# A change to a kernel

A Trainium2 kernel in raw Bass. Each change is traced through the code before it is run; then its result is given, and at the end why.

## The inputs

From the reference program:

~~~python
kernel_name = 'mk_gnn_ffn_d1_gnn_r8_0d09bc'
_drawn_inputs = setup_inputs
def setup_inputs(seed: int=0):
    np.random.seed(seed)
    _w = jnp.asarray
    def _rec_inputs():
        import jax
        import jax.numpy as jnp
        _gk = jax.random.key(seed)
        x = -0.000125 + 0.9999 * jax.random.normal(jax.random.fold_in(_gk, 1), (8192, 512), jnp.float32)
        src = jax.random.randint(jax.random.fold_in(_gk, 2), (131072,), 0, 8192, jnp.int32)
        dst = jax.random.randint(jax.random.fold_in(_gk, 3), (131072,), 0, 8192, jnp.int32)
        _o = jnp.argsort(dst, stable=True)
        src = src[_o]
        dst = dst[_o]
        edge_weight = jax.random.uniform(jax.random.fold_in(_gk, 12), (131072,), jnp.float32, 0.0, 0.999998)
        return (x, src, dst, edge_weight)
    x, src, dst, edge_weight = _rec_inputs()
    def _L0_gnn_setup():
        import jax, jax.numpy as jnp
        import numpy as np
        N_NODES = 8192
        N_EDGES = 65536
        FEAT_DIM = 512
        EMBED_DIM = 512
        key = jax.random.key(seed)
        k1, k2, k3, k4, k5 = jax.random.split(key, 5)
        x = jax.random.normal(k1, (N_NODES, FEAT_DIM), dtype=jnp.float32)
        limit = float(np.sqrt(6.0 / (EMBED_DIM + FEAT_DIM)))
        weight = jax.random.uniform(k2, (EMBED_DIM, FEAT_DIM), dtype=jnp.float32, minval=-limit, maxval=limit)
        row = jax.random.randint(k3, (N_EDGES,), 0, N_NODES, dtype=jnp.int64)
        col = jax.random.randint(k4, (N_EDGES,), 0, N_NODES, dtype=jnp.int64)
        vals = jax.random.uniform(k5, (N_EDGES,), dtype=jnp.float32)
        return {'x': x, 'weight': weight, 'row': row, 'col': col, 'vals': vals}
    _L0_gnn_all = _L0_gnn_setup()
    _L0_gnn_in = {k: v for k, v in _L0_gnn_all.items() if k in ('weight',)}
    del _L0_gnn_all
    def _L0_ffn_setup():
        import jax, jax.numpy as jnp
        import numpy as np
        MARK_AX = 0
        OP_MUL = 1
        OPCODE_BASE = 2
        ALU_LO, ALU_HI = (64, 80)
        AX_CARRY_LO, AX_CARRY_HI = (96, 112)
        OUTPUT_LO, OUTPUT_HI = (128, 144)
        NIB_A, NIB_B, RESULT, OP_START = (0, 1, 2, 3)
        GE_DIM = 160
        N_POS = 8
        N_LAYERS = 7
        OPCODE = 27
        def _decode_nibble(x16):
            return jnp.argmax(x16 > 0.5, axis=-1).astype(x16.dtype)
        key = jax.random.key(seed)
        k1, k2, k3 = jax.random.split(key, 3)
        x_bd = jax.random.uniform(k1, (4, 1024, 512), dtype=jnp.float32)
        W = jax.random.normal(k2, (N_LAYERS, GE_DIM, GE_DIM), dtype=jnp.float32) * 0.05
        b = jax.random.normal(k3, (N_LAYERS, GE_DIM), dtype=jnp.float32) * 0.01
        return {'x_bd': x_bd, 'W': W, 'b': b}
    _L0_ffn_all = _L0_ffn_setup()
    _L0_ffn_in = {k: v for k, v in _L0_ffn_all.items() if k in ('W', 'b')}
    del _L0_ffn_all
    return {'x': x, 'src': src, 'dst': dst, 'edge_weight': edge_weight, 'L0_gnn_weight': _L0_gnn_in['weight'], 'L0_ffn_W': _L0_ffn_in['W'], 'L0_ffn_b': _L0_ffn_in['b']}
def setup_inputs(seed=0):
    import zlib
    import numpy as np
    out = dict(_drawn_inputs(seed))
    spreads = {}
    factors = {}
    for name, (base, spread) in spreads.items():
        noise = np.random.default_rng([zlib.crc32(name.encode()), seed]).standard_normal(out[name].shape)
        drawn = base * np.exp(spread * noise) if base else spread * noise
        out[name] = jnp.asarray(drawn.astype(out[name].dtype))
    for name, factor in factors.items():
        out[name] = (out[name] * factor).astype(out[name].dtype)
    return out
~~~

## The kernel

This version passes the check below. Parts that the changes do not touch are left out, as marked.

~~~python
from contextlib import ExitStack
from itertools import chain, islice
import concourse.bass as bass
from concourse import mybir
F32 = mybir.dt.float32
I32 = mybir.dt.int32
I16 = mybir.dt.int16
BF16 = mybir.dt.bfloat16
ALU = mybir.AluOpType
ACT = mybir.ActivationFunctionType
AX_X = mybir.AxisListType.X
def gnn_ffn(nc, x, src, dst, edge_weight, gnn_w, ffn_w, ffn_b, x_blocks, out):
    P = 128
    N, D = x.shape
    E = src.shape[0]
    T = N // P
    KD = D // P
    PARTS = 4
    NC = E // (P * PARTS)
    NS = NC + T - 1
    NSP = NC + T
    AHEAD = 8
    MORE = 2 * AHEAD
# ... lines 24 to 31 stand in the diff
    XS = 8
    FILLED = 36
    SR = 8
    AGG = 4
# ... lines 36 to 40 left out
    LAST_STEPS = 64
    L, G = ffn_w.shape[0], ffn_w.shape[1]
    GH = G // 2
# ... lines 44 to 46 left out
    QT = T // QUARTERS
    GS = 216
    PASSES = -(-QT * P // GS)
    HOT_TILES = [(h * QT, QT) for h in range(QUARTERS - 1)] + [(T - QT, QT // 2), (T - QT // 2, QT // 2)]
    PIECES = 7
# ... lines 52 to 58 left out
    MAGIC = float(3 << 22)
    assert N == 1 << KEY and 1 << QB == NC * P and NC + T < D and T == 64 and 32 * PARTS <= P
    def sort_slots():
        yield "pack", 0, 0
        for k in range(1, QB + 1):
            if k > 7:
                yield "turn", k, 0
                for _ in range(TURN_SLOTS):
                    yield "rest", k, 0
                yield "turned", k, 0
            if k <= 7:
                yield "flip", k, 0
            for j in reversed(range(min(k, 7) if k <= 7 else 7, k) if k > 7 else range(k)):
                yield "keys", k, j
                yield "weights", k, j
            if 7 < k < QB:
                yield "turn", k, 1
                for _ in range(TURN_SLOTS):
                    yield "rest", k, 1
                yield "turned", k, 1
                for j in reversed(range(7)):
# ... lines 80 to 105 stand in the diff
                if g and vector > end - 12.0 and not is_open:
                    head = at
                    break
                if what in ON_TENSOR:
                    while n < KD * T - 2 and tensor + of_block / 2 < vector:
                        tensor, n = tensor + of_block, n + 1
                    behind.append((n, g, what))
                    vector = max(vector, tensor) + back
                    tensor = max(vector - back, tensor) + turn
                    is_open = True
                elif what != "rest":
                    is_open = False
                vector += vector_times.get(what, 0.0)
                if what == "weights" and flips_behind(k, j):
                    vector += 0.25
                inverts.append(0)
                while b < LOADS and (vector > start + (b * LT + 1.7) * tile or what in ON_TENSOR and b <= n // (KD * LT)):
# ... lines 123 to 125 left out
    LAST = (PARTS - 1) * NS
# ... lines 127 to 134 left out
    assert FIRST_HOTS + QT // 2 < FIRST_PACK
    BEHIND_BLOCK, INVERTS, HEAD = plan()
    def slots_with_steps():
        left = [(g, slot) for g in range(1, PARTS) for slot in SORT_SLOTS[HEAD if g == 1 else 0:]]
        def share(what):
            return {"keys": 1.0, "weights": 0.9, "turned": 0.9, "flip": 0.4, "rest": 0.5}.get(what, 0.7)
        found = [0] * (PARTS * NS)
        for part in range(1, PARTS):
            shares = [share(what) for g, (what, _, _) in left if g == part]
            first, end = max(0, (part - 1) * NS - LAST_STEPS), part * NS - LAST_STEPS
            room, at = (end - first) / sum(shares), 0.0
# ... lines 146 to 150 left out
    with ctx:
        def sb(name, shape, dt=F32):
            return ctx.enter_context(nc.sbuf_tensor(name, shape, dt))
        def sem(name):
            return ctx.enter_context(nc.semaphore(name))
        h_dram = nc.dram_tensor("h_rows", [N, D], F32, kind="Internal").ap()
        EARLY = 2 * LH * 2 * GP + 4 * GP + 4 * 2 * GS
# ... lines 158 to 166 stand in the diff
        region = rows[:, T * D:T * D + REGION]
        summed_dram = nc.dram_tensor("summed_rows", [(T - KEPT) * P, D], F32, kind="Internal").ap()
        def carver(start, end):
            at = [start]
            def carve(n, dt=F32):
                at[0] += n
                assert at[0] <= end, (at[0], end)
                v = region[:, at[0] - n:at[0]]
                return v if dt == F32 else v.bitcast(dt)
            return carve
        all_xT = region[:, AT_S - XS * D:AT_S]
        xT = all_xT.rearrange("p (s k n) -> p s k n", s=XS, k=KD)
        w_load = all_xT[:, (XS - KD) * D:XS * D].rearrange("p (k f) -> p k f", k=KD)
        carve = carver(AT_S, AT_IOTA)
# ... lines 181 to 184 left out
        wide_ring = rows[:, KEPT * D:T * D + AT_S].rearrange("p (s f) -> p s f", s=WIDE)
        ring = region[:, 0:AT_S].rearrange("p (s f) -> p s f", s=RING)
        def ring_of(g):
            return (wide_ring, WIDE) if g < STAGED_PARTS else (ring, RING)
        spread = region[:, AT_S:AT_EARLY].rearrange("p (s n) -> p s n", s=SR)
        carve = carver(AT_EARLY, AT_IOTA)
# ... lines 191 to 197 left out
        summed_out = act_area[:, 0:OUTS * D].rearrange("p (s f) -> p s f", s=OUTS)
        act_f = act_area[0:GP, :].rearrange("p (b h n) -> p b h n", b=2, h=2)
        first_hot = act_area.bitcast(BF16).rearrange("p (t n) -> p t n", t=QT)
# ... lines 201 to 215 stand in the diff
        tile_end = carve(T).bitcast(I32)
        carve = carver(0, AT_EARLY)
        two_hots = carve(QT * GS).bitcast(BF16).rearrange("p (s t n) -> p s t n", s=2, t=QT)
# ... lines 219 to 221 left out
        f_both_i = carve(3 * QT, I32).rearrange("p (s t) -> p s t", s=3)
        f_pair = carve(2 * QT).rearrange("p (t s) -> p t s", t=QT)
        f_res = carve(4 * GS)[0:1, :].rearrange("p (s n) -> p s n", s=2)
        answer = carve(GS // 2)[0:1, :].bitcast(BF16)
        carve = carver(AT_SORT, AT_TAB)
# ... lines 227 to 233 stand in the diff
        f_top = carve(QT * 4).rearrange("p (t g) -> p t g", t=QT)
        f_val = carve(QT * 4).rearrange("p (t g) -> p t g", t=QT)
        marked = carve(T)
# ... lines 237 to 247 left out
        active = carve(QUARTERS * PASSES, I32)[0:1, :].rearrange("p (h n) -> p h n", h=QUARTERS)
        more = carve(1, I32)[0:1, :]
        ones_b = carve(P // 2)[0:1, :].bitcast(BF16)
        iota_p = sb("iota_p", [P, P])
        ident = sb("ident", [P, P])
# ... lines 253 to 259 stand in the diff
        signs = sb("signs", [P, 8])
        top_f = sb("top_f", [P, NC // P])
        top_i = sb("top_i", [P, NC // P], I32)
        far_one = sb("far_one", [1, 1])
        far_i = sb("far_i", [1, 1], I32)
        m_col = sb("m_col", [T, 1])
        last_col = sb("last_col", [T, 1])
        w_sum = sb("w_sum", [P, 2 * KD])
        eps = sb("eps", [P, 1])
        x_sum = sb("x_sum", [P, T])
        x_sq = sb("x_sq", [P, T])
        x_neg = sb("x_neg", [P, T])
        x_sd = sb("x_sd", [P, T])
        x_rstd = sb("x_rstd", [P, T])
        all_sum, all_sq = x_sum, x_sq
        neg_mean = sb("neg_mean", [P, 1])
        rev = sb("rev", [P, 64])
        bias = sb("bias", [GP, 2, L - 1])
        fw_out = sb("fw_out", [GP, 2])
        b_out = sb("b_out", [1, 1])
        psum = ctx.enter_context(nc.psum_tensor("psum", [P, 8 * D], F32))
        banks = psum[:, 0:AGG * D].rearrange("p (t f) -> p t f", t=AGG)
# ... lines 282 to 287 stand in the diff
            return bank(5 + 2 * (h % 2))[0:PIECES, 0:GS]
        spread_bank, out_bank = bank(6)[:, 0:GS], bank(4)[0:1, 0:2 * GS]
        def turned_layer(l):
            return bank(5 + l % 2)[0:GH, 0:2 * G]
        turned_keys = bank(KEY_BANK)[:, 0:NC]
        turned_weights = bank(WEIGHT_BANK)[:, 0:NC]
        counted = bank(WEIGHT_BANK)[:, NC:NC + T + 1]
        s_w = sem("w_loaded")
        s_edge = [[sem(f"{what}_loaded{g}") for what in ("src", "dst", "weight")] for g in range(PARTS)]
# ... lines 297 to 299 left out
        s_sort = [sem(f"sort_steps{g}") for g in range(PARTS)]
        s_turn_k = [sem(f"keys_turned_psum{g}") for g in range(PARTS)]
        s_turn_w = [sem(f"weights_turned_psum{g}") for g in range(PARTS)]
        s_key_in = [sem(f"higher_keys_turned{g}") for g in range(PARTS)]
        s_index = sem("parts_indexed")
# ... lines 305 to 310 stand in the diff
        s_sd, s_rstd = sem("x_deviations"), sem("x_deviations_inverted")
        s_xt = [sem(f"xT_loaded{j}") for j in range(XS // 2)]
        s_mm, s_hev = sem("multiplied"), sem("h_evacuated")
# ... lines 314 to 316 left out
        s_gat = [sem(f"rows_gathered{k}") for k in range(RING)]
# ... lines 318 to 357 left out
        def counters(eng, *names):
            found = [ctx.enter_context(eng.register(name)) for name in names]
            for register in found:
                eng.reg_mov(register, 0)
            return found
        def ranges(g, i):
            first, last = max(0, i - NC + 1), min(T - 1, i)
            return ({"min_val": g * T + 1 + first, "max_val": g * T + 1 + last},
                    {"min_val": g * NC + 1 + i - last, "max_val": g * NC + 1 + i - first})
        def not_below_zero(eng, loaded, wanted):
            for of, to in zip(loaded, wanted):
                eng.reg_alu(to, of, 0, ALU.max)
        def row_of(g):
            return slice(32 * g, 32 * g + 1)
        SORT_STEPS = {"pack": 3, "flip": 1, "keys": 3, "weights": 2}
        def steps_of(what, k, j):
            return SORT_STEPS.get(what, 0) + (what == "weights" and flips_behind(k, j))
        def weights_of(g):
            return other_weights, weight[g]
        def progress(turn):
            steps = turns = buffer = 0
            for what, k, j in SORT_SLOTS:
                if what == "turn":
                    if turns == turn:
                        break
                    turns += 1
                steps += steps_of(what, k, j)
                buffer ^= what == "weights"
            return steps, buffer
# ... lines 387 to 393 stand in the diff
                sp.dma_start(x1[:, i * n:(i + 1) * n, :],
                             x[i * n * P:(i + 1) * n * P, :].rearrange("(t p) f -> p t f", p=P)).then_inc(s_x[i], 16)
            def load_pair(b):
                if b >= XS // 2:
                    sp.wait_ge(s_mm, 2 * b - XS + 2)
                elif 2 * b >= XS - KD:
# ... lines 400 to 412 left out
            more_x, more_edges = iter(range(FIRST_LOADS, LOADS)), iter(range(1, PARTS))
# ... lines 414 to 431 left out
            def load_ffn():
                sp.wait_ge(s_fz, 3)
                for k in range(OUTS):
                    sp.wait_ge(s_summed[k], 16 * len(range(k, STAGED_PARTS * (T - KEPT), OUTS)))
# ... lines 436 to 454 left out
            def landed(c):
                sp.wait_ge(s_gat[c % RING], 16 * (c // RING + 1))
# ... lines 457 to 469 left out
            for h in range(QUARTERS):
                t = slice(h * QT, (h + 1) * QT)
# ... lines 472 to 476 left out
            go, = counters(sp, "sp_more")
            sp.wait_ge(s_more, 1)
            sp.reg_load(go, more)
            store_hots(QUARTERS - 1)
            with sp.If_ne(go, 0):
                sp.wait_ge(r_added, 1)
                for h in range(QUARTERS):
                    t = slice(h * QT, (h + 1) * QT)
                    sp.dma_start(out_v[:, t, OUT0:late], x1[:, t, OUT0:late]).then_inc(r_out, 16)
                sp.wait_ge(r_out, 16 * QUARTERS)
            sp.wait_ge(s_out, 16 * (2 * QUARTERS + len(HOT_TILES)))
        @block.gpsimd
        def _(pool):
# ... lines 490 to 496 stand in the diff
            pool.affine_select(out=ident[:, :], in_=ones[:, :], compare_op=ALU.is_equal, fill=0.0, base=0,
                               pattern=[[1, P]], channel_multiplier=-1).then_inc(s_const, 1)
            pool.affine_select(out=before[:, :], in_=ones[:, :], compare_op=ALU.is_gt, fill=0.0, base=0,
                               pattern=[[1, P]], channel_multiplier=-1).then_inc(s_const, 1)
            pool.iota(rev[:, :], [[0, 4], [-1, 16]], base=16, channel_multiplier=0,
                      allow_small_or_imprecise_dtypes=True).then_inc(s_const, 1)
            pool.wait_ge(s_edge[0][1], 16)
            pool.tensor_copy(far_f, dst_i[0]).then_inc(s_far_f, 1)
# ... lines 505 to 508 left out
            ends = counters(pool, *[f"chunk_end{k}" for k in range(MORE)])
            ended, far_read, far = counters(pool, "chunk_ended", "rows_read", "rows_wanted")
            held, holds = [None], {}
            def slot_free(c):
                g, i = divmod(c, NC)
                if held[0] != c // MORE:
                    pool.wait_ge(s_tab, g + 1)
                    pool.reg_load(ends, chunk_end[row_of(g), i // MORE * MORE:(i // MORE + 1) * MORE])
                    held[0] = c // MORE
                not_below_zero(pool, ends[i % MORE:i % MORE + 1], [ended])
# ... lines 519 to 532 left out
            for c in range(CH):
# ... lines 534 to 539 left out
                if c >= RING:
                    pool.wait_ge(s_gat[c % RING], 16 * (c // RING))
# ... lines 542 to 545 left out
                if KEPT + c + 1 < T:
                    pool.wait_ge(s_sd, (KEPT + c + 1) // LT + 1)
# ... lines 548 to 555 left out
                ).then_inc(s_gat[c % RING], 16)
            for h in range(QUARTERS):
                pool.wait_ge(s_mark, h + 1)
                for n in range(h * QT, (h + 1) * QT):
                    pool.tensor_scalar(x1[:, n, :], x1[:, n, :], gain[:, n:n + 1], shift[:, n:n + 1],
                                       ALU.mult, ALU.add).then_inc(s_y, 1)
        @block.scalar
        def _(act):
# ... lines 564 to 593 left out
            def w_out(k):
                act.wait_ge(s_wtr, k + 1)
                act.activation(wT[:, k, :], bank(k), ACT.Copy).then_inc(s_wev, 1)
            def h_rows_out(n):
# ... lines 598 to 602 left out
                act.activation(h_out[:, n % 4, :], bank(n % 4), ACT.Copy, scale=x_rstd[:, n:n + 1]).then_inc(s_hev, 1)
# ... lines 604 to 640 left out
            def seed(u):
# ... lines 642 to 644 left out
                given = x1[:, u % T, :]
                if k is not None and u // T <= STAGED_PARTS:
                    act.wait_ge(s_seed_in[k % SEEDS], 16 * (k // SEEDS + 1))
                    given = seed_in[:, k % SEEDS, :]
                act.activation(bank((u + 1) % AGG), given, ACT.Copy).then_inc(s_seed, 1)
# ... lines 650 to 654 left out
            def add_up(u, n):
                act.wait_ge(s_done, ended[0])
                k = outside(u)
                if k is not None and u // T < STAGED_PARTS:
                    if k >= OUTS:
                        act.wait_ge(s_summed[k % OUTS], 16 * (k // OUTS))
                    act.activation(summed_out[:, k % OUTS, :], bank((u + 1) % AGG), ACT.Copy).then_inc(s_agg, 1)
                else:
                    act.activation(x1[:, n, :], bank((u + 1) % AGG), ACT.Copy).then_inc(s_agg, 1)
# ... lines 664 to 682 left out
            for u in range(PARTS * T):
# ... lines 684 to 692 left out
                else:
                    act.wait_ge(s_done, ended[0])
                    act.activation(x1[:, n, :], bank((u + 1) % AGG), ACT.Copy, accum_out=all_sum[:, n:n + 1]).then_inc(s_agg, 1)
# ... lines 696 to 723 left out
            go, layers, passes = counters(act, "act_more", "act_layers", "act_passes")
            act.wait_ge(s_more, 1)
            act.reg_load(go, more)
            with act.If_ne(go, 0):
                for h in range(QUARTERS):
                    with act.Fori(1, PASSES) as m:
                        act.reg_load(go, active[0:1, h, bass.ds(m, 1)])
                        with act.If_ne(go, 0):
# ... lines 732 to 734 left out
                            for l in range(L - 1):
                                act.reg_add(layers, layers, 1)
                                for e in range(2):
                                    act.wait_ge(r_fs[e], layers)
                                    act.activation(act_f[:, l % 2, e, :], bank(2 * (l % 2) + e)[0:GP, 0:2 * GS], ACT.Relu,
                                                   bias=bias[:, e, l:l + 1]).then_inc(r_fa[e], 1)
        @block.vector
        def _(dve):
            steps = [0]
            def step(ins):
                steps[0] += 1
                ins.then_inc(s_v, 1)
# ... lines 747 to 753 stand in the diff
            for i in range(7):
                last = dve.tensor_scalar(bits_i[:, i:i + 1], part_i[:, :], i, 1, ALU.logical_shift_right, ALU.bitwise_and)
            step(last)
            step(dve.tensor_scalar(signs[:, 0:7], bits_i[:, 0:7], -2.0, 1.0, ALU.mult, ALU.add))
            dve.tensor_tensor(signs[:, 0:6], signs[:, 0:6], signs[:, 1:7], ALU.mult)
            step(dve.tensor_scalar(signs[:, 7:8], signs[:, 6:7], -1.0, None, ALU.mult))
            def flip_rows(k, a):
                if k < 14:
                    return dve.tensor_scalar(a, a, signs[:, k - 8:k - 7], None, ALU.mult)
                blocks = a.rearrange("p (b n) -> p b n", n=P)
                if k == 14:
                    dve.tensor_scalar(blocks[:, 0::2, :], blocks[:, 0::2, :], signs[:, 6:7], None, ALU.mult)
                    return dve.tensor_scalar(blocks[:, 1::2, :], blocks[:, 1::2, :], signs[:, 7:8], None, ALU.mult)
                return dve.tensor_scalar(blocks[:, 1::2, :], blocks[:, 1::2, :], -1.0, None, ALU.mult)
            def sort_edges(g):
                done = turns = now = half = 0
                is_turned = False
                weights = weights_of(g)
                keys_now, weights_now = keys[0], weights[0]
# ... lines 773 to 775 left out
                    return both(a, j)[:, :, 0, :], both(a, j)[:, :, 1, :]
                def single(a, j):
                    return a.rearrange("p (b d) -> p b d", d=1 << (j if j < 7 else j - 7))
# ... lines 779 to 785 stand in the diff
                        dve.tensor_tensor(keys[0].bitcast(I32), keys[1].bitcast(I32), dst_i[g], ALU.bitwise_or
                                          ).then_inc(s_sort[g], 1)
                        dve.wait_ge(s_edge[g][2], 16)
                        dve.tensor_copy(weights_now, weight[g]).then_inc(s_sort[g], 1)
                        done += 3
                    elif what == "flip":
                        a = keys[now]
                        dve.wait_ge(s_sort[g], done)
                        if k == 1:
                            v = a.rearrange("p (b q) -> p b q", q=4)[:, :, 2:4]
                            dve.tensor_scalar(v, v, -1.0, None, ALU.mult).then_inc(s_sort[g], 1)
                        elif k < 7:
                            u = 1 << (k - 1)
                            v = a.rearrange("p (b q) -> p b q", q=4 * u)[:, :, u:3 * u]
                            dve.tensor_scalar(v, v, -1.0, None, ALU.mult).then_inc(s_sort[g], 1)
                        elif k == 7:
                            v = a.rearrange("p (b s q) -> p b s q", s=2, q=64)
                            dve.tensor_scalar(v[:, :, 0, :], v[:, :, 0, :], odd_sign[:, 0:1], None, ALU.mult)
                            dve.tensor_scalar(v[:, :, 1, :], v[:, :, 1, :], odd_sign[:, 1:2], None, ALU.mult
# ... lines 805 to 807 left out
                    elif what == "keys":
# ... lines 809 to 819 left out
                        dve.tensor_copy(weights[1 - now], weights_now).then_inc(s_sort[g], 1)
# ... lines 821 to 823 left out
                    elif what == "weights":
                        dve.wait_ge(s_sort[g], done - 1)
                        dve.tensor_tensor(to_high, low, high, ALU.max).then_inc(s_sort[g], 1)
                        if flips_behind(k, j):
                            dve.wait_ge(s_sort[g], done + 1)
                            flip_rows(k + 1, keys[1 - now]).then_inc(s_sort[g], 1)
                            done += 1
                        dve.wait_ge(s_sort[g], done)
                        dve.copy_predicated(both(weights[1 - now], j),
                                            swap.unsqueeze(2).to_broadcast(both(weights_now, j).shape),
                                            both(weights_now, j)[:, :, ::-1, :]).then_inc(s_sort[g], 1)
                        done += 2
                        now = 1 - now
                        half = 1 - half
                        keys_now, weights_now = keys[now], weights[now]
                    elif what == "turned":
                        turns += 1
                        weights_now, is_turned = turned_weights, True
                        dve.wait_ge(s_turn_k[g], turns)
                        first = 6 if j else k - 1
                        dve.tensor_copy(pairs(keys_now, first)[1], pairs(turned_keys, first)[1]).then_inc(s_key_in[g], 1)
                        dve.wait_ge(s_key_in[g], turns)
                    elif what == "index":
                        if g == 0:
                            dve.wait_ge(s_far_f, 1)
# ... lines 849 to 865 stand in the diff
                                          ).then_inc(s_fin[g], 1)
                    elif what == "counts":
# ... lines 868 to 874 stand in the diff
                        dve.tensor_scalar(over, iota_n[0:T, 0:NSP], last_col[:, 0:1], None, ALU.is_gt)
                        dve.tensor_scalar(keys[1 - now][0:T, :], iota_n[0:T, 0:NC], m_col[:, 0:1], None, ALU.is_ge
                                          ).then_inc(s_fin[g], 1)
                    elif what == "rows":
                        dve.wait_ge(s_stair[g], 3)
                        r = row_of(g)
                        for cols, summed in ((slice(0, NC), turned_keys[r, :]), (slice(NC, NSP), counted[r, 0:T])):
                            dve.tensor_scalar(tile_of[r, cols], summed, float(g * T + 1), None, ALU.add)
# ... lines 883 to 888 stand in the diff
            def invert(b):
                dve.wait_ge(s_sd, b + 1)
                dve.reciprocal(x_rstd[:, b * LT:(b + 1) * LT], x_sd[:, b * LT:(b + 1) * LT]).then_inc(s_rstd, 1)
                inverted[0] += 1
            second = sort_edges(1)
            for what, ready in zip(chain(sort_edges(0), islice(second, HEAD)), INVERTS):
                if not centred[0]:
                    dve.wait_ge(s_wmean, 1)
                    for k in range(KD // 2, KD):
                        dve.tensor_scalar(w_load[:, k, :], w_load[:, k, :], w_sum[:, KD + k:KD + k + 1], None, ALU.add
                                          ).then_inc(s_wc, 1)
# ... lines 900 to 921 stand in the diff
                dve.wait_ge(s_fwt, l + 1)
                dve.tensor_copy(fwT[0:GH, :, l, :].rearrange("p h (s e) -> p h s e", s=2)[:, :, :, 0:GH],
                                turned_layer(l).rearrange("p (h s e) -> p h s e", h=2, s=2)).then_inc(s_fwe, 1)
# ... lines 925 to 929 left out
            def prepare(h):
                t = slice(h * QT, (h + 1) * QT)
                def wide(a, n):
                    return a[:, t].unsqueeze(2).to_broadcast([P, QT, n])
                dve.wait_ge(s_alldev, h + 1)
                dve.tensor_scalar(all_mean[:, t], all_sum[:, t], 1.0 / D, None, ALU.mult).then_inc(s_gain, 1)
                dve.reciprocal(all_rstd[:, t], all_sd[:, t]).then_inc(s_gain, 1)
                yield
                dve.wait_ge(s_gain, 4 * h + 2)
                dve.tensor_scalar(gain[:, t], all_rstd[:, t], 1.0, None, ALU.add).then_inc(s_gain, 1)
                dve.scalar_tensor_tensor(shift[:, t], all_mean[:, t], -1.0, all_rstd[:, t], ALU.mult, ALU.mult
                                         ).then_inc(s_gain, 1)
                yield
                dve.tensor_tensor(nib, x1[:, t, NIB0:NIB0 + 64], wide(all_mean, 64), ALU.subtract)
                yield
# ... lines 945 to 950 left out
                dve.tensor_tensor(nib, nib, wide(all_rstd, 64), ALU.mult).then_inc(s_norm, 1)
# ... lines 952 to 983 left out
            def slot_hots(h):
                for i in range(QT):
                    last = hot_of_tile(h, i, slot_hot(h))
                    if i == QT - 1:
                        last.then_inc(s_hotf, 1)
# ... lines 989 to 1034 left out
            def pick(first, n, unread):
                for i in range(n):
                    last = dve.scalar_tensor_tensor(unread[:, i, :], iota_n[:, 1:GS + 1], slot_of[:, first + i:first + i + 1],
# ... lines 1038 to 1055 left out
            def add_hots(h):
                buffer, packs = ((1, 2), (0, 3), (0, 3), (1, 4))[h]
                dve.wait_ge(s_pk, packs)
                for k, (first, n) in enumerate(HOT_TILES):
                    if first // QT == h:
                        known_slots(first, n)
                        dve.wait_ge(s_sp, h + 1)
                        pick(first, n, two_hots[:, buffer]).then_inc(s_spe, 1)
# ... lines 1064 to 1068 left out
            dve.wait_ge(s_done, PARTS * NS)
# ... lines 1070 to 1092 left out
            with dve.If_ne(go, 0):
                dve.wait_ge(s_out, 16 * (2 * QUARTERS + len(HOT_TILES)))
                for h in range(QUARTERS):
                    t = slice(h * QT, (h + 1) * QT)
                    with dve.Fori(1, PASSES) as m:
                        dve.reg_load(go, active[0:1, h, bass.ds(m, 1)])
                        with dve.If_ne(go, 0):
                            dve.reg_add(passes, passes, 1)
                            again(dve.tensor_scalar(slot_of[:, t], slot_of[:, t], -float(GS), None, ALU.add))
                            for i in range(QT):
                                last = hot_of_tile(h, i, two_hots[:, 0])
                            last.then_inc(r_hotf, 1)
# ... lines 1105 to 1114 left out
        def _(pe):
            pe.wait_ge(s_const, 5)
            def turn_w():
                pe.wait_ge(s_wc, KD)
                for k in range(KD):
                    for j in range(KD):
                        last = pe.transpose(bank(k)[:, j * P:(j + 1) * P], w_load[:, j, k * P:(k + 1) * P], ident[:, :])
                    last.then_inc(s_wtr, 1)
            def multiply(n):
# ... lines 1124 to 1128 left out
                for k in range(KD):
                    last = pe.matmul(bank(n % 4), xT[:, n % XS, k, :], wT[:, k, :], start=(k == 0), stop=(k == KD - 1))
                    if k == KD - 1:
                        last.then_inc(s_mm, 1)
# ... lines 1133 to 1135 left out
            def turn_edges(g, turn):
                steps, buffer = progress(turn)
                pe.wait_ge(s_sort[g], steps - 1)
                for b in range(NC // P):
                    last = pe.transpose(bank(KEY_BANK)[:, b * P:(b + 1) * P], keys[buffer][:, b * P:(b + 1) * P], ident[:, :])
                last.then_inc(s_turn_k[g], 1)
                pe.wait_ge(s_sort[g], steps)
                for b in range(NC // P):
                    last = pe.transpose(bank(WEIGHT_BANK)[:, b * P:(b + 1) * P],
                                        weights_of(g)[buffer][:, b * P:(b + 1) * P], ident[:, :])
                last.then_inc(s_turn_w[g], 1)
            def turn_maxima(g):
# ... lines 1148 to 1157 stand in the diff
                              start=(b == 0), stop=(b == blocks - 1))
                for b in range(blocks):
                    last = pe.matmul(counted[0:T, T:T + 1], below[:, b * T:(b + 1) * T], ones[:, 0:1],
                                     start=(b == 0), stop=(b == blocks - 1))
# ... lines 1162 to 1172 stand in the diff
                    turn_edges(g, turned[g])
                    turned[g] += 1
                elif what == "maxima summed":
                    turn_maxima(g)
                elif what == "counts summed":
# ... lines 1178 to 1183 stand in the diff
            def turn_layer(l):
                pe.wait_ge(s_fw, 32)
                if l >= 2:
                    pe.wait_ge(s_fwe, l - 1)
                for d in range(2):
                    for e in range(2):
                        o = d * G + e * GH
                        last = pe.transpose(turned_layer(l)[:, o:o + GH], fw_load[:, e, l, d * GH:(d + 1) * GH],
                                            ident[0:GH, 0:GH])
                last.then_inc(s_fwt, 1)
            def rank_quarter(h):
                t = slice(h * QT, (h + 1) * QT)
# ... lines 1196 to 1200 left out
                pe.matmul(ranks(h), ones[:, :], upto[:, h, :], start=True, stop=False)
                pe.matmul(ranks(h)[:, 0:QT], before[:, :], marked[:, t], start=False, stop=True).then_inc(s_rank2, 1)
            def sum_pack(h, hots, into):
                for i in range(QT):
                    last = pe.matmul(into, f_in[:, h * QT + i, 0:PIECES], hots[:, i, :], start=(i == 0), stop=(i == QT - 1))
                return last
# ... lines 1207 to 1215 left out
            walk = counters(pe, *[f"pe_tile{k}" for k in range(MORE)])
            minus_tile, chunk, tile_wanted, chunk_wanted = counters(
                pe, "minus_tile", "chunk", "tile_wanted", "chunk_wanted")
            def add_step(g, i):
# ... lines 1220 to 1228 left out
                slot = g * NS + i
                pe.wait_ge(s_op, slot + 1)
# ... lines 1231 to 1255 left out
            def first_layer(e, of_pass):
                for s in range(2):
                    last = pe.matmul(halves(0)[e][:, s * GS:(s + 1) * GS], fw_in[0:PIECES, s, half_rows[e]], packed[:, of_pass, :],
# ... lines 1259 to 1263 left out
            def last_layer():
                for d in range(2):
                    last = pe.matmul(out_bank, fw_out[:, d:d + 1], act_f[:, (L - 2) % 2, d, :],
# ... lines 1267 to 1284 left out
            pe.wait_ge(s_agg, PARTS * T)
            begin_pass(0)
            for h in range(QUARTERS):
                for l in range(L - 1):
                    if l:
                        for d in range(2):
                            pe.wait_ge(s_fa[d], h * (L - 1) + l)
                            for e in range(2):
                                last = layer(l, d, e)
                                if d == 1:
                                    last.then_inc(s_fs[e], 1)
# ... lines 1296 to 1316 left out
            with pe.If_ne(go, 0):
                for h in range(QUARTERS):
                    with pe.Fori(1, PASSES) as m:
                        pe.reg_load(go, active[0:1, h, bass.ds(m, 1)])
                        with pe.If_ne(go, 0):
# ... lines 1322 to 1327 left out
                            for l in range(1, L - 1):
                                pe.reg_add(layers, layers, 1)
                                for d in range(2):
                                    pe.wait_ge(r_fa[d], layers)
                                    for e in range(2):
                                        last = layer(l, d, e)
                                        if d == 1:
                                            last.then_inc(r_fs[e], 1)
# ... lines 1336 to 1342 left out
def kernel(**inputs):
# ... lines 1344 to 1349 left out
    for name in _INS:
        a = _np.ascontiguousarray(inputs[name])
        arrays[f"in_{name}"] = a
        args.append(nc.dram_tensor(f"in_{name}", a.shape, _mybir.dt.from_np(a.dtype), kind="ExternalInput").ap())
# ... lines 1354 to 1357 left out
    args.append(nc.dram_tensor("in_x_blocks", blocks.shape, _mybir.dt.from_np(blocks.dtype), kind="ExternalInput").ap())
    args.append(nc.dram_tensor("out_0", inputs["x"].shape, _mybir.dt.float32, kind="ExternalOutput").ap())
# ... lines 1360 to 1362 left out
~~~

## The check

Each version is built for the chip and then run in the instruction-level simulator with its race detector on. The run must end, and the outputs must be finite and agree with the reference within bounds. A version can fail by a data race, a semaphore race, a deadlock, NaN or inf, wrong values, a read of memory that it has not written, or a refusal by the build. The simulator fills memory that was never written with NaN and refuses most reads of bytes that still belong to an earlier tile. The race detector takes semaphore waits and drains, with what follows from them, as order. Queue order serves between TensorE's matmuls and transposes, except in the row-tile case below; on another engine it does not order a compute instruction's write after an earlier compute instruction's read, whatever the distance. It also counts as data races, when nothing orders them, two engines on one PSUM bank and 32-partition quadrant, reads included; two matmuls from different row tiles of one tiling mode into one bank and quadrant; and two Pool instructions in which different Q7 cores both read or both write the same 16 partitions, the cores being counted from each operand's start partition. A wait on an engine's compute instruction covers its earlier compute instructions. Most reads of SBUF or PSUM bytes last written under another tensor's name are refused, padding included.

## Change 1, to the kernel above

~~~diff
--- before.py
+++ after.py
@@ -24,8 +24,8 @@
     CH = PARTS * NC
     KEY = 13
     QB = (NC * P).bit_length() - 1
-    RING = 10
-    KEPT = 4
+    RING = 14
+    KEPT = 20
     STAGED_PARTS = 2
     WIDE = T - KEPT + RING
     SEEDS, OUTS = 3, 3
@@ -80,26 +80,25 @@
                     yield "keys", k, j
                     yield "weights", k, j
         yield "index", 0, 0
-        yield "source", 0, 0
-        for what in ("maxima", "counts", "rows"):
+        for what in ("maxima", "counts", "rows", "steps"):
             yield what + " summed", 0, 0
             for _ in range(TURN_SLOTS):
                 yield "rest", 0, 0
             yield what, 0, 0
     TURNS = 2 * (QB - 7) - 1
     SORT_SLOTS = list(sort_slots())
-    ON_TENSOR = ("turn", "maxima summed", "counts summed", "rows summed")
+    ON_TENSOR = ("turn", "maxima summed", "counts summed", "rows summed", "steps summed")
     assert sum(what == "turn" for what, _, _ in SORT_SLOTS) == TURNS
     assert sum(what == "weights" for what, _, _ in SORT_SLOTS) % 2 == 1
     def flips_behind(k, j):
         return k >= 7 and k < QB and j == 0
     def plan():
-        vector_times = {"pack": 6.7, "flip": 0.38, "keys": 0.6, "weights": 0.556, "turned": 0.0, "maxima": 2.5,
-                        "counts": 2.0, "rows": 2.0, "index": 0.4, "source": 0.8}
+        vector_times = {"pack": 6.7, "flip": 0.38, "keys": 0.6, "weights": 0.556, "turned": 0.0, "maxima": 3.6,
+                        "counts": 2.0, "rows": 3.2, "steps": 1.0, "index": 0.4}
         turn, of_block, back, start = 0.75, 0.8575, 0.8, 15.5
         tile = KD * of_block
         vector, tensor, n, behind, inverts, b = 3.0, start, 0, [], [], 0
-        end = start + T * tile + turn * (TURNS + 3)
+        end = start + T * tile + turn * (TURNS + 4)
         head, is_open = 0, False
         for g in range(2):
             for at, (what, k, j) in enumerate(SORT_SLOTS):
@@ -158,9 +157,11 @@
         AT_S = RING * D
         AT_EARLY = AT_S + SR * P
         AT_IOTA = AT_EARLY + EARLY
-        AT_DATA = AT_IOTA + N // 2
-        AT_SORT = AT_DATA + PARTS * 3 * NC
-        AT_TAB = AT_SORT + 4 * NC
+        COUNTED = (PARTS - 1) * NS + T + 2
+        AT_DATA = AT_IOTA + COUNTED // 2 + 1
+        PART = NC + 2 * NSP
+        AT_SORT = AT_DATA + PARTS * PART
+        AT_TAB = AT_SORT + 6 * NC
         REGION = AT_TAB + NSP + NC + T
         rows = sb("rows", [P, T * D + REGION])
         x1 = rows[:, 0:T * D].rearrange("p (t f) -> p t f", f=D)
@@ -201,15 +202,23 @@
         fw_load = act_f.rearrange("p b h n -> p (b h n)")[0:GH, 0:2 * LH * G].rearrange("p (h l d) -> p h l d", h=2, l=LH)
         iota_n = region[:, AT_IOTA:AT_DATA].bitcast(I16)
         carve = carver(AT_DATA, AT_SORT)
-        parts = [(carve(NC, I32), carve(NC), carve(NC)) for _ in range(PARTS)]
-        dst_i, src_f, weight = ([part[i] for part in parts] for i in range(3))
+        dst_i, step_rows, step_weights = [], [], []
+        for _ in range(PARTS):
+            dst_i.append(carve(NC, I32))
+            step_rows.append(carve(NSP))
+            step_weights.append(carve(NSP))
+        src_i = [given[:, 0:NC].bitcast(I32) for given in step_rows]
+        weight = [given[:, 0:NC] for given in step_weights]
         carve = carver(AT_SORT, AT_TAB)
         keys = [carve(NC), carve(NC)]
         rest = carve(2 * NC)
         swaps = [rest[:, i * NC // 2:(i + 1) * NC // 2].bitcast(I32) for i in range(2)]
         other_weights = rest[:, NC:2 * NC]
         below = other_weights[:, 0:NC // P * T]
-        over = rest[0:T, 0:NSP]
+        over = rest[0:T, 2 * NC - NSP:2 * NC]
+        turned_src, turned_wgt = carve(NC), carve(NC)
+        step_hots = region[:, AT_SORT:AT_SORT + 2 * NSP].rearrange("p (b i) -> p b i", b=2)
+        assert 2 * NSP <= 4 * NC - NSP and NC == 2 * P
         carve = carver(AT_TAB, REGION)
         tile_of = carve(NSP).bitcast(I32)
         chunk_end = carve(NC).bitcast(I32)
@@ -227,7 +236,7 @@
         packed = carve(2 * GS)[0:PIECES, :].rearrange("p (s n) -> p s n", s=2)
         def slot_hot(h):
             return two_hots[:, h % 2] if h else first_hot
-        carve = carver(AT_DATA, AT_DATA + 3 * (PARTS - 1) * NC)
+        carve = carver(AT_DATA, AT_DATA + (PARTS - 1) * PART)
         nib = carve(QT * 64).rearrange("p (t j) -> p t j", t=QT)
         picks = carve(3 * QT).rearrange("p (t c) -> p t c", t=QT)
         mark_axis = carve(QT).rearrange("p (t c) -> p t c", t=QT)
@@ -253,7 +262,8 @@
         before = sb("before", [P, P])
         ones = sb("ones", [P, P])
         part_i = sb("part_i", [P, 1], I32)
-        part_f = sb("part_f", [P, 1])
+        part_f = sb("part_f", [P, 2])
+        row_q = sb("row_q", [P, P])
         odd_i = sb("odd_i", [P, 1], I32)
         odd_sign = sb("odd_sign", [P, 2])
         bits_i = sb("bits_i", [P, 8], I32)
@@ -282,6 +292,7 @@
         def bank(i, n=1):
             return psum[:, i * D:(i + n) * D]
         LOW_BANK, KEY_BANK, WEIGHT_BANK = 4, 6, 7
+        ROW_BANK, SHARE_BANK = 4, 5
         def ranks(h):
             return bank((7, 7, 6, 4)[h])[:, 0:QT + 1]
         def pack_bank(h):
@@ -305,6 +316,7 @@
         s_fin = [sem(f"staircase_steps{g}") for g in range(PARTS)]
         s_stair = [sem(f"staircase_sums{g}") for g in range(PARTS)]
         s_tab = sem("parts_tabled")
+        s_rec = sem("parts_in_order_of_steps")
         s_sum, s_wmean, s_wc = sem("row_sums"), sem("w_means"), sem("w_centred")
         s_wtr, s_wev = sem("w_transposed"), sem("w_evacuated")
         s_mean = sem("x_means_known")
@@ -387,7 +399,7 @@
         @block.sync
         def _(sp):
             def load_edges(g):
-                for to, given, done_by in zip((src_f[g].bitcast(I32), dst_i[g], weight[g]), (src, dst, edge_weight), s_edge[g]):
+                for to, given, done_by in zip((src_i[g], dst_i[g], weight[g]), (src, dst, edge_weight), s_edge[g]):
                     sp.dma_start(to, given.rearrange("(g p t) -> g p t", g=PARTS, p=P)[g]).then_inc(done_by, 16)
             def load_x(i):
                 n = T // LOADS
@@ -490,7 +502,7 @@
             pool.iota(iota_p[:, :], [[1, P]], base=0, channel_multiplier=0,
                       allow_small_or_imprecise_dtypes=True).then_inc(s_const, 1)
             pool.iota(part_i[:, :], [[0, 1]], base=0, channel_multiplier=1).then_inc(s_const, 1)
-            pool.iota(iota_n, [[1, N]], base=0, channel_multiplier=0,
+            pool.iota(iota_n[:, 0:COUNTED], [[1, COUNTED]], base=0, channel_multiplier=0,
                       allow_small_or_imprecise_dtypes=True).then_inc(s_const, 1)
             pool.memset(ones[:, :], 1.0).then_inc(s_const, 1)
             pool.wait_ge(s_const, 4)
@@ -747,7 +759,9 @@
                 dve.wait_ge(s_v, steps[0])
             step(dve.memset(eps[:, :], EPS))
             dve.wait_ge(s_const, 2)
-            dve.tensor_copy(part_f[:, :], part_i[:, :])
+            dve.tensor_copy(part_f[:, 0:1], part_i[:, :])
+            dve.tensor_scalar(part_f[:, 1:2], part_i[:, :], float(P), None, ALU.add)
+            dve.tensor_scalar(row_q[:, :], iota_p[:, :], -1.0 / P, None, ALU.mult)
             step(dve.tensor_scalar(odd_i[:, :], part_i[:, :], 1, None, ALU.bitwise_and))
             step(dve.tensor_scalar(odd_sign[:, 1:2], odd_i[:, :], 2.0, -1.0, ALU.mult, ALU.add))
             step(dve.tensor_scalar(odd_sign[:, 0:1], odd_sign[:, 1:2], -1.0, None, ALU.mult))
@@ -779,7 +793,7 @@
                 for what, k, j in SORT_SLOTS:
                     if what == "pack":
                         dve.wait_ge(s_edge[g][0], 16)
-                        dve.tensor_scalar(keys[1].bitcast(I32), src_f[g].bitcast(I32), KEY, 0x3C000000,
+                        dve.tensor_scalar(keys[1].bitcast(I32), src_i[g], KEY, 0x3C000000,
                                           ALU.logical_shift_left, ALU.bitwise_or).then_inc(s_sort[g], 1)
                         dve.wait_ge(s_edge[g][1], 16)
                         dve.wait_ge(s_sort[g], 1)
@@ -849,17 +863,17 @@
                         dve.wait_ge(s_sort[g], done)
                         dve.tensor_scalar(dst_i[g], keys[now].bitcast(I32), N - 1, None, ALU.bitwise_and
                                           ).then_inc(s_index, 1)
-                    elif what == "source":
-                        src_i = keys[1 - now].bitcast(I32)
-                        step(dve.tensor_scalar(src_i, keys[now].bitcast(I32), KEY, N - 1,
-                                               ALU.logical_shift_right, ALU.bitwise_and))
-                        dve.tensor_copy(src_f[g], src_i).then_inc(s_fin[g], 1)
                     elif what == "maxima":
                         dve.wait_ge(s_stair[g], 1)
                         step(dve.tensor_reduce(top_f[:, :], turned_keys.rearrange("p (b n) -> p b n", n=P), AX_X, ALU.max))
                         step(dve.tensor_scalar(top_i[:, :], top_f[:, :].bitcast(I32), KEY + 7, T - 1,
                                                ALU.logical_shift_right, ALU.bitwise_and))
-                        step(dve.tensor_copy(top_f[:, :], top_i[:, :]))
+                        dve.tensor_copy(top_f[:, :], top_i[:, :])
+                        rows_i = keys[1 - now].bitcast(I32)
+                        dve.tensor_copy(turned_wgt, turned_weights)
+                        step(dve.tensor_scalar(rows_i, turned_keys.bitcast(I32), KEY, N - 1,
+                                               ALU.logical_shift_right, ALU.bitwise_and))
+                        dve.tensor_scalar(turned_src, rows_i, -1.0 / P, None, ALU.mult)
                         dve.tensor_tensor(below.rearrange("p (b t) -> p b t", t=T),
                                           iota_p[:, 0:T].unsqueeze(1).to_broadcast([P, NC // P, T]),
                                           top_f[:, :].unsqueeze(2).to_broadcast([P, NC // P, T]), ALU.is_ge
@@ -868,7 +882,7 @@
                         dve.wait_ge(s_const, 7)
                         dve.wait_ge(s_stair[g], 2)
                         step(dve.tensor_scalar(m_col[:, :], counted[0:T, T:T + 1], float(NC - 1), None, ALU.min))
-                        step(dve.tensor_tensor(last_col[:, :], m_col[:, :], part_f[0:T, :], ALU.add))
+                        step(dve.tensor_tensor(last_col[:, :], m_col[:, :], part_f[0:T, 0:1], ALU.add))
                         r = row_of(g)
                         dve.scalar_tensor_tensor(tile_end[r, :], counted[r, 0:T], float(NC - 1),
                                                  iota_n[r, g * NS + 1:g * NS + 1 + T], ALU.min, ALU.add)
@@ -883,6 +897,16 @@
                         dve.scalar_tensor_tensor(chunk_end[r, :], turned_weights[r, :], float(g * NS + 1),
                                                  iota_n[r, 0:NC], ALU.add, ALU.add).then_inc(s_tab, 1)
                         dve.wait_ge(s_tab, g + 1)
+                        for b in range(NC // P):
+                            for cols, summed in ((slice(0, NC), turned_keys), (slice(NC, NSP), counted[:, 0:T])):
+                                last = dve.scalar_tensor_tensor(step_hots[:, b, cols], summed, part_f[:, b:b + 1],
+                                                                iota_n[:, cols], ALU.add, ALU.is_equal)
+                        last.then_inc(s_fin[g], 1)
+                    elif what == "steps":
+                        dve.wait_ge(s_stair[g], 4)
+                        dve.tensor_copy(step_rows[g], bank(ROW_BANK)[:, 0:NSP])
+                        dve.tensor_copy(step_weights[g], bank(SHARE_BANK)[:, 0:NSP]).then_inc(s_rec, 1)
+                        dve.wait_ge(s_rec, g + 1)
                     yield what
             inverted = [0]
             centred = [False]
@@ -900,22 +924,12 @@
                     centred[0] = True
                 for _ in range(ready):
                     invert(inverted[0])
-            walk = counters(dve, *[f"dve_tile{k}" for k in range(MORE)])
-            minus_tile, of_step = counters(dve, "dve_minus_tile", "dve_chunk")
             def build(g, i):
-                if i % MORE == 0:
-                    dve.reg_load(walk, tile_of[row_of(g), i:i + MORE])
-                of_tile, of_chunk = ranges(g, i)
-                dve.reg_alu(minus_tile, walk[i % MORE], -1, ALU.mult)
-                dve.reg_alu(of_step, minus_tile, g * T + 1 + g * NC + 1 + i, ALU.add)
-                tile = dve.snap(walk[i % MORE], **of_tile)
-                chunk = dve.snap(of_step, **of_chunk)
                 slot = g * NS + i
                 if slot >= SR:
                     dve.wait_ge(s_done, slot + 1 - SR)
-                dve.scalar_tensor_tensor(spread[:, slot % SR, :], iota_n[:, bass.ds((tile - (g * T + 1)) * P, P)],
-                                         src_f[g][:, bass.ds(chunk - (g * NC + 1), 1)],
-                                         weight[g][:, bass.ds(chunk - (g * NC + 1), 1)].to_broadcast([P, P]),
+                dve.scalar_tensor_tensor(spread[:, slot % SR, :], row_q[:, :], step_rows[g][:, i:i + 1],
+                                         step_weights[g][:, i:i + 1].to_broadcast([P, P]),
                                          ALU.is_equal, ALU.mult).then_inc(s_op, 1)
             def read_layer(l):
                 dve.wait_ge(s_fz, 4)
@@ -1148,10 +1162,13 @@
                 steps, buffer = progress(TURNS)
                 pe.wait_ge(s_sort[g], steps)
                 for b in range(NC // P):
-                    last = pe.transpose(bank(KEY_BANK)[:, b * P:(b + 1) * P], keys[buffer][:, b * P:(b + 1) * P], ident[:, :])
+                    pe.transpose(bank(KEY_BANK)[:, b * P:(b + 1) * P], keys[buffer][:, b * P:(b + 1) * P], ident[:, :])
+                for b in range(NC // P):
+                    last = pe.transpose(bank(WEIGHT_BANK)[:, b * P:(b + 1) * P],
+                                        weights_of(g)[buffer][:, b * P:(b + 1) * P], ident[:, :])
                 last.then_inc(s_stair[g], 1)
             def sum_counts(g):
-                pe.wait_ge(s_fin[g], 2)
+                pe.wait_ge(s_fin[g], 1)
                 blocks = NC // P
                 for b in range(blocks):
                     pe.matmul(counted[:, 0:T], ones[:, :], below[:, b * T:(b + 1) * T],
@@ -1162,11 +1179,19 @@
                 last.then_inc(s_stair[g], 1)
             def sum_rows(g):
                 buffer = progress(TURNS)[1]
-                pe.wait_ge(s_fin[g], 3)
+                pe.wait_ge(s_fin[g], 2)
                 pe.matmul(turned_keys, ones[0:T, :], over[:, 0:NC], start=True, stop=True)
                 pe.matmul(counted[:, 0:T], ones[0:T, :], over[:, NC:NSP], start=True, stop=True)
                 pe.matmul(turned_weights, ones[0:T - 1, :], keys[1 - buffer][0:T - 1, :],
                           start=True, stop=True).then_inc(s_stair[g], 1)
+            def sum_steps(g):
+                pe.wait_ge(s_fin[g], 3)
+                rows_sum, share_sum = bank(ROW_BANK)[:, 0:NSP], bank(SHARE_BANK)[:, 0:NSP]
+                pe.matmul(rows_sum, turned_src[:, 0:P], step_hots[:, 0, :], start=True, stop=False)
+                pe.matmul(rows_sum, turned_src[:, P:NC], step_hots[:, 1, :], start=False, stop=False)
+                pe.matmul(rows_sum, ones[0:T, :], over, start=False, stop=True)
+                pe.matmul(share_sum, turned_wgt[:, 0:P], step_hots[:, 0, :], start=True, stop=False)
+                pe.matmul(share_sum, turned_wgt[:, P:NC], step_hots[:, 1, :], start=False, stop=True).then_inc(s_stair[g], 1)
             turned = [0] * PARTS
             def of_sort(g, what):
                 if what == "turn":
@@ -1178,6 +1203,8 @@
                     sum_counts(g)
                 elif what == "rows summed":
                     sum_rows(g)
+                elif what == "steps summed":
+                    sum_steps(g)
             turn_w()
             for n in range(T):
                 multiply(n)
~~~

### Trace

1. Hunks in order.
- RING 10→14, KEPT 4→20, so WIDE goes 70→58.
- `sort_slots`: "source" goes; "steps summed"/"steps" are added; ON_TENSOR and the plan times follow.
- Layout: iota region 4096→512 words, PART 768→896, sort area 1024→1536.
- `src_f` goes; `step_rows`, `step_weights`, `turned_src`, `turned_wgt` and `step_hots` come; `over` moves.
- The late carver over AT_DATA is resized by PART.
- `part_f` gets two columns; `row_q` is added.
- ROW_BANK 4, SHARE_BANK 5 and semaphore s_rec are added.
- Edge loads go to `src_i`; `iota_n` is filled for COUNTED elements.
- DVE: constants, pack, maxima, counts, rows, steps and build change.
- PE: turn_maxima also transposes weights, the s_fin numbers fall by one, and sum_steps is added.

2. Sizes. N=8192, T=64, NC=256, NS=319, NSP=320. Ring +2048 words, iota −3584, data +512, sort +512: the region shrinks by 512 words (2048 bytes) per partition. `row_q` takes 512 bytes and `part_f` four more. The total does not grow.

3. Does `iota_n` still reach every read? COUNTED = 3·319+64+2 = 1023, and 1023//2+1 = 512 words hold 1024 int16. The largest printed read, `iota_n[r, g * NS + 1:g * NS + 1 + T]` at g=3, ends at 1022. The others end at 320 and 217. All were written. `dve.wait_ge(s_const, 7)` stands before the first use.

4. Ring. `wide_ring` spans (64−20+14)·512 words = 58 slots = WIDE. `all_xT` is the last 8 of 14 ring slots, inside the region. The tile wait `(KEPT + c + 1) // LT + 1` starts at tile 21 for c=0 and covers tile 63 at c=42. `s_gat[c % RING]` uses one modulus in the printed places. The slot_free bookkeeping at lines 519 to 532 is left out; the printed part takes its sizes from names.

5. Overlaps in the sort area. `step_hots` is 640 words: both key buffers plus rest[0:128]. `over` is rest[192:512], and 640 ≤ 704 holds. `below` is rest[256:384], under `over`. Is `below` still being read when `over` is written? "counts" waits `s_stair[g], 2`, which sum_counts increments on its last matmul, and matmuls complete in order. Is `keys[1 - now]`, read by sum_rows, overwritten too soon? "rows" waits s_stair 3 before `step_hots`. The new turned buffers lie beyond `rest`, in carved words.

6. Semaphores. "maxima" brings s_fin to 1, "counts" to 2, "rows" to 3; PE waits for 1, 2, 3 in sum_counts, sum_rows, sum_steps. s_stair goes 1, 2, 3, 4 and DVE waits for the same values. The lost "source" increment is thus renumbered on both sides. s_rec rises once per part, with `dve.wait_ge(s_rec, g + 1)` behind it.

7. Maxima. turn_maxima writes banks 6 and 7 after all of s_sort. The number of "weights" slots is odd, so buffer=1 names weight[g], the sorted one. Could PE overwrite bank 7 while DVE copies it? `counted` in bank 7 is written only after s_fin 1, which is attached to the `below` op behind the copy. `step(...)` on rows_i waits for it before `turned_src` reads it. rows_i lies in keys[0], which "counts" rewrites; the `turned_src` read precedes s_fin 1, and "counts" runs after s_stair 2, so this is ordered. The shift and mask read PSUM as int32 and write SBUF, a single PSUM input.

8. The arithmetic. Transposed column: turned[q, b·128+p] = key[p, chunk b·128+q]. `step_hots[q, b, i]` is 1 when tile(i)+q+128b = i, that is chunk = i−tile(i), which is what the removed `of_step` gave. At i=0 tile is 0 and chunk 0. For pad i=319, last_col ≤ 255+63 = 318, so tile = 64 and chunk = 255, within range. Columns 256 to 319 come from `counted[:, 0:T]`, 64 wide, filled on all 128 rows by `ones[0:T, :]`.

9. sum_steps yields −src/128 from the one-hot plus tile from `over`. That equals −(src−128·tile)/128, compared with `row_q` = −q/128. Every value is a 13-bit integer divided by a power of two, so equality is exact; −0.0 compares equal to 0. An edge of another tile gives a value outside −127/128..0 and no match. The weight is the one-hot pick of turned_wgt. Padding enters no build, since i < 319.

10. Matmul operands: lhsT [128,128], rhs [128,320], output 320 fp32 ≤ 512, one bank each. Bank 4's group opens with start=True, then adds K=128 and K=64 matmuls; banks 4 and 5 are separate zero regions. Are these different row tiles of one tiling mode? The K=64 operands start at partition 0 and the others span the array, so no second row tile of one mode appears.

11. Who else uses banks 4 and 5? Sums use banks 0 to 3, h rows `bank(n % 4)`. `turned_layer(l)` uses 5 and 6, `ranks` 4 at h=3, `out_bank` 4, pack_bank 5 and 7: all late. Layer 1 already lived in the sort's bank 6, so that layer had to follow part 3's sort; where the layers are issued is left out. `LOW_BANK` = 4 has no printed use, and where ScalarE puts its statistics' elementwise output (lines 564 to 593) is left out. This stays the open point.

12. Build. Its reads of `step_rows[g]` follow the s_rec wait. The DMA bytes under them were consumed by pack after the edge waits, and PE's transposes of weight[g] ended before s_stair 1. The writes use the same tensor `rows`, so no foreign name arises. The removed register loads carried no semaphore wait. The s_done wait on the spread slot stays.

13. Next part. pack rewrites keys[1] and other_weights, which PE read in sum_steps. DVE waited for s_stair 4, raised by the final matmul, so the reads are over.

14. Constants. `row_q` reads `iota_p` after `s_const, 2`; iota_p and part_i are the first two increments. The following step on odd_i waits and covers both new writes. The single-column use was updated to `part_f[0:T, 0:1]`.

15. Deadlock. PE takes "steps summed" from the same slot list as DVE, after "rows" and before "steps", with rests between. Its wait is met by the preceding DVE slot. Each part should finish 64 steps before its first step is due, so the eight further slots fit.

16. Weighing. The riskiest new access is sum_steps reading `step_hots` over the old keys and writing banks 4 and 5. It is closed by `pe.wait_ge(s_fin[g], 3)` and `dve.wait_ge(s_stair[g], 4)`, apart from unseen users of banks 4 and 5. No printed line shows a fault, so a pass is forecast, with a bank conflict as the likeliest alternative.

Verdict before the run: it passes the check (chance of passing: 75 in 100).

### Result

The version passed the check. It also gave the right result on a Trainium2 chip.

## Why change 1 passed

A near version failed with a data race:

~~~text
PsumBankConflict: PSUM bank conflict (core 0): DVE READ(psum) and the earlier PE WRITE(psum) both use PSUM bank 7, partitions 0-31, and nothing orders them: the earlier instruction is PE instruction #239 and engine DVE is only synchronized with PE instructions through #233.
Prior Instruction I-22421 :  PE Matmult out=[dt.float32@psum_set+3840:[[4096, 128], [1, 64]]] in=[dt.float32@rows_set+49920:[[51264, 128], [1, 64]], dt.float32@ones_set:[[128, 128], [1, 128]]] start_tensor_calc=False stop_tensor_calc=True tile_size=(128, 128) tile_position=(0, 0) 
[cut]
~~~

From that version to this one:

~~~diff
--- before.py
+++ after.py
@@ -869,14 +869,14 @@
                         step(dve.tensor_scalar(top_i[:, :], top_f[:, :].bitcast(I32), KEY + 7, T - 1,
                                                ALU.logical_shift_right, ALU.bitwise_and))
-                        step(dve.tensor_copy(top_f[:, :], top_i[:, :]))
+                        dve.tensor_copy(top_f[:, :], top_i[:, :])
+                        rows_i = keys[1 - now].bitcast(I32)
+                        dve.tensor_copy(turned_wgt, turned_weights)
+                        step(dve.tensor_scalar(rows_i, turned_keys.bitcast(I32), KEY, N - 1,
+                                               ALU.logical_shift_right, ALU.bitwise_and))
+                        dve.tensor_scalar(turned_src, rows_i, -1.0 / P, None, ALU.mult)
                         dve.tensor_tensor(below.rearrange("p (b t) -> p b t", t=T),
                                           iota_p[:, 0:T].unsqueeze(1).to_broadcast([P, NC // P, T]),
                                           top_f[:, :].unsqueeze(2).to_broadcast([P, NC // P, T]), ALU.is_ge
                                           ).then_inc(s_fin[g], 1)
-                        rows_i = keys[1 - now].bitcast(I32)
-                        step(dve.tensor_scalar(rows_i, turned_keys.bitcast(I32), KEY, N - 1,
-                                               ALU.logical_shift_right, ALU.bitwise_and))
-                        dve.tensor_scalar(turned_src, rows_i, -1.0 / P, None, ALU.mult)
-                        dve.tensor_copy(turned_wgt, turned_weights)
                     elif what == "counts":
                         dve.wait_ge(s_const, 7)
~~~

The place that could most easily break is PSUM bank 7. After the weights are transposed, it holds `turned_weights` in columns 0 to 255, and `counted` in the columns from 256. In "maxima" VectorE copies the weights out with `dve.tensor_copy(turned_wgt, turned_weights)`. TensorE then writes `counted[:, 0:T]` into the same bank as soon as `pe.wait_ge(s_fin[g], 1)` passes. In the version that passes, the copy stands before the `below` operation that carries `.then_inc(s_fin[g], 1)`, so the wait covers it.

The near version issued `below` with its increment first and the copy afterwards. TensorE was free to write while VectorE read.

The message fits. Its output offset is 3840 = 7·512 + 256, 64 columns wide, which is `counted[:, 0:T]`. Its input at rows offset 49920 is the second block of `below` (the sort area starts at 49088 in `rows`, `other_weights` starts 768 further on, one block is 64). The VectorE instruction is cut from the message, but the copy is the only VectorE read of bank 7 between the waits for `s_stair` 1 and 2: the reduction and the shift read `turned_keys`, which is bank 6.

The deciding rule is in the message and in the Trainium skill's page on PSUM: two engines on one bank and 32-partition quadrant need an order, even at disjoint columns. The near version on a chip: not run.

The trace in hindsight. Step 7 decided it: it asked whether TensorE could overwrite bank 7 during the copy and closed that with "the `below` op behind the copy", which is exactly where the near version differs. Step 16 ranked `sum_steps` as riskier.

Step 3 is false in "The others end at 320 and 217": reads such as `iota_n[r, 0:NC]` end at 256, still below 1023.

Step 15's "eight further slots" is a guess: the net gain is `TURN_SLOTS` + 1, and that constant is not printed. Step 11's order of the late layers also rested on left-out lines. The pass settles the checker's view of banks 4 and 5 and the schedule; the chip run gave the right result.

To carry over. When a change adds a VectorE read of a PSUM bank that TensorE writes next, even at other columns, check that the read stands before the instruction whose increment lets TensorE go on.
